# A change to a kernel

A Trainium2 kernel in raw Bass. Each change is traced through the code before it is run; then its result is given, and at the end why.

## The inputs

The reference program's inputs, by name, type and shape:

~~~text
x: float32 [1024, 512]
src: int32 [17408]
dst: int32 [17408]
L0_gnn_weight: float32 [512, 512]
L0_gnn_bias: float32 [512]
L0_ffn_gate_w: float32 [512, 16]
L0_ffn_gate_b: float32 [16]
L0_ffn_w1: float32 [16, 512, 1024]
L0_ffn_b1: float32 [16, 1024]
L0_ffn_w2: float32 [16, 1024, 512]
L0_ffn_b2: float32 [16, 512]
L0_ffn_gamma: float32 [16, 512]
L0_ffn_beta: float32 [16, 512]
L1_gnn_gate_W: float32 [512, 4]
L1_gnn_gate_b: float32 [4]
L1_gnn_Wl: float32 [4, 2, 512, 512]
L1_gnn_bl: float32 [4, 2, 512]
L1_gnn_Wr: float32 [4, 2, 512, 512]
L1_ffn_controller: float32 [512, 16, 4]
L1_ffn_f1: float32 [512, 16, 4, 32]
L1_ffn_f2: float32 [16, 4, 32, 512]
~~~

## The kernel

This version passes the check below. Parts that the changes do not touch are left out, as marked.

~~~python
from contextlib import ExitStack
import concourse.bass as bass
import concourse.mybir as mybir
P = 128
ALU = mybir.AluOpType
ACT = mybir.ActivationFunctionType
AX = mybir.AxisListType
F32 = mybir.dt.float32
F16 = mybir.dt.float16
FR = mybir.dt.float32r
I32 = mybir.dt.int32
N, D = 1024, 512
TT, DC = N // P, D // P
LN_EPS = 1e-5
class Chain:
    def __init__(self, sem):
        self.eng, self.sem, self.n = None, sem, 0
    def on(self, eng):
        self.eng = eng
        return self
    def __call__(self, ins):
        self.n += 1
        ins.then_inc(self.sem, 1)
        self.eng.wait_ge(self.sem, self.n)
class Kit:
    def __init__(self, nc, ctx):
        self.nc = nc
        self.semaphores = set()
        self.dve_chain = Chain(self.sem(ctx, "dve_own"))
        self.pool_chain = Chain(self.sem(ctx, "pool_own"))
    def sb(self, ctx, name, shape, dt=F32):
        return ctx.enter_context(self.nc.sbuf_tensor(name, shape, dt))
    def ps(self, ctx, name, shape, dt=F32):
        return ctx.enter_context(self.nc.psum_tensor(name, shape, dt))
    def sem(self, ctx, name):
        handle = ctx.enter_context(self.nc.semaphore(name))
        assert handle.num not in self.semaphores
        self.semaphores.add(handle.num)
        return handle
def rsqrt_steps(dve, step, out, var, eps, half, tmp):
    step(dve.tensor_scalar(half, var, eps, None, ALU.add))
    dve.tensor_scalar(tmp.bitcast(I32), half.bitcast(I32), 1, None, ALU.logical_shift_right)
    step(dve.tensor_scalar(half, half, -0.5, None, ALU.mult))
    step(dve.tensor_scalar(out.bitcast(I32), tmp.bitcast(I32), -1.0, float(0x5F3759DF), ALU.mult, ALU.add))
    for _ in range(3):
        if len(out.shape) == 2 and out.shape[1] == 1:
            step(dve.tensor_scalar(tmp, out, out, half, ALU.mult, ALU.mult))
        else:
            step(dve.tensor_tensor(tmp, out, out, ALU.mult))
            step(dve.tensor_tensor(tmp, tmp, half, ALU.mult))
        step(dve.scalar_tensor_tensor(out, tmp, 1.5, out, ALU.add, ALU.mult))
def row_stats(dve, st, t):
    return dve.bn_stats(st.stats[:, t, :], st.x[:, t, :])
def norm_stats(dve, step, st):
    for t in range(TT):
        ins = dve.bn_aggr(st.mv[:, t, :], st.stats[:, t, :])
    step(ins)
    step(dve.tensor_copy(st.var[:, :], st.mv[:, :, 1]))
    rsqrt_steps(dve, step, st.rstd[:, :], st.var[:, :], LN_EPS, st.half[:, :], st.tmp[:, :])
def norm_tile(dve, st, xn, t):
    return dve.tensor_scalar(xn[:, t, :], st.x[:, t, :], st.mv[:, t, 0:1], st.rstd[:, t:t + 1],
                             ALU.subtract, ALU.mult)
def product(pe, ps, left, right, n, start, stop, **kw):
    terms = [(a, b, i) for i in range(n) for a, b in ((0, 0), (0, 1), (1, 0))]
    for u, (a, b, i) in enumerate(terms):
        ins = pe.matmul(ps, left(a, i), right(b, i), start=start and u == 0, stop=stop and u == len(terms) - 1, **kw)
    return ins
E = 17408
EC = E // P
G = 5
ECP = EC + 2 * G
WD = 64
NW = N // WD
WN = WD * TT
CODE = 8
LB = 8
VISITS = 2 * G
GROUPS = -(-EC // G)
EXTRA = (GROUPS - 2) * NW
COUNT_MAX = 4095
class Persistent:
    def __init__(self, kit, ctx, graph_ctx):
# ... lines 83 to 95 left out
        self.rest_dram = kit.nc.dram_tensor("rest_dram", (P, TT, N), F32, kind="Internal").ap()
def turn_tile(pe, ps, st, t, xn_ready, xnT_ready, xnT_turned):
    pe.wait_ge(xn_ready, t + 1)
    if t >= 2:
        pe.wait_ge(xnT_ready, t - 1)
    for c in range(DC):
        ins = pe.transpose(ps[:, t % 2, c * P:(c + 1) * P], st.xn[:, t, c * P:(c + 1) * P], st.ident[:, :])
    ins.then_inc(xnT_turned, 1)
def take_tile(act, ps, st, t, xnT_ready, xnT_turned):
    act.wait_ge(xnT_turned, t + 1)
    act.activation(st.xnT[:, :, t * P:(t + 1) * P], ps[:, t % 2, :].rearrange("p (c m) -> p c m", m=P), ACT.Copy
                   ).then_inc(xnT_ready, 1)
def stage_graph(kit, st, x, src, dst, weight, bias):
    nc = kit.nc
    with ExitStack() as ctx:
# ... lines 111 to 182 left out
        with nc.Block() as block:
# ... lines 184 to 220 left out
            def _(dve):
# ... lines 222 to 294 left out
                with dve.Fori(0, extras) as i:
                    chunk = dve.value_load(extra_c[0:1, bass.ds(i, 1)], min_val=0, max_val=EC)
                    w = dve.value_load(extra_w[0:1, bass.ds(i, 1)], min_val=0, max_val=NW - 1)
                    for k in range(G):
                        dve.wait_ge(slots_free, i * G + (k + 1))
                        dve.tensor_scalar(hot_code[:, k, :], iota_16[:, :], ends[:, 1, bass.ds(chunk + k, 1)],
                                          shift[:, bass.ds(w, 1)], ALU.subtract, ALU.is_equal).then_inc(slots_full, 1)
                    dve.wait_ge(slots_free, i * G + 2 * G)
                    dve.tensor_tensor(exact[:, :, bass.ds(w * WD, WD)], exact[:, :, bass.ds(w * WD, WD)],
                                      ps_c[:, 0, :].rearrange("p (d h) -> p h d", h=TT), ALU.add
                                      ).then_inc(extra_taken, 1)
                def take_window(w):
                    dve.wait_ge(slots_free, extras * G + (w * VISITS + VISITS + G))
                    dve.tensor_tensor(exact[:, :, w * WD:(w + 1) * WD], exact[:, :, w * WD:(w + 1) * WD],
                                      ps_c[:, w % 2, :].rearrange("p (d h) -> p h d", h=TT), ALU.add
                                      ).then_inc(window_taken, 1)
                for w in range(NW):
# ... lines 312 to 314 left out
                    for i in range(VISITS):
                        dve.wait_ge(slots_free, extras * G + (w * VISITS + i + 1))
                        dve.tensor_scalar(hot_code[:, i % G, :], iota_16[:, :], ends[:, 1, bass.ds(first + i, 1)],
                                          float(-WN * w), ALU.subtract, ALU.is_equal).then_inc(slots_full, 1)
                    if w >= 1:
                        take_window(w - 1)
# ... lines 321 to 330 left out
                rsqrt_steps(dve, step, dinv[:, :], deg[:, :], 1.0, st.half[:, :], st.tmp[:, :])
                dve.nop().then_inc(dinv_ready, 1)
                dve.wait_ge(h_ready, TT)
                for t in range(TT):
# ... lines 335 to 356 left out
                with dve.If(dve.value_load(st.many[0:1, 0:1], min_val=0, max_val=1)):
                    for i in range(2 * TT):
# ... lines 359 to 362 left out
                        dve.tensor_tensor(rest[:, i % 2, :], exact[:, s, half], st.countT[:, s, half].bitcast(F32),
                                          ALU.subtract).then_inc(rest_ready, 1)
            @block.tensor
            def _(pe):
# ... lines 367 to 381 left out
                def weigh(m, c):
                    pe.wait_ge(xnT_ready, m + 1)
                    ins = pe.matmul(ps_m[:, m % 4, :], st.xnT[:, c, m * P:(m + 1) * P], wgt[:, c, :],
                                    start=c == 0, stop=c == DC - 1)
                    if c == DC - 1:
                        ins.then_inc(h_done, 1)
                def turn_count(t):
                    for half in range(2):
                        if t >= 1:
                            pe.wait_ge(turned_taken, t)
                        else:
                            pe.wait_ge(xnT_ready, TT)
                        for j in range(4):
                            ins = pe.transpose(ps_t[:, half, j * P:(j + 1) * P],
                                               exact[:, 4 * half + j, t * P:(t + 1) * P], st.ident[:, :])
                        ins.then_inc(turned, 1)
                pe.nop().then_inc(slots_free, G)
                pe.wait_ge(w_in, 32)
                pe.wait_ge(consts, 2)
                pe.wait_ge(table_ready, 1)
                def low_hot(chunk, i):
                    return hot_lo[:, bass.ds(chunk + i, 1), :].rearrange("p o m -> p (o m)")
                extras = pe.value_load(most[0:1, 0:1], min_val=1, max_val=EXTRA)
                low = pe.value_load(most[0:1, 1:2], min_val=1, max_val=EC // LB)
                pe.nop().then_inc(extra_taken, 1)
                with pe.Fori(0, extras) as i:
                    chunk = pe.value_load(extra_c[0:1, bass.ds(i, 1)], min_val=0, max_val=EC)
# ... lines 409 to 458 left out
                def low_hots(k):
                    for i in range(LB):
                        c = k * LB + i
                        ins = act.activation(away[:, k % 2, i, :], iota_16[:, 0:P], ACT.Abs, bias=ends[:, 0, c:c + 1])
                    ins.then_inc(away_ready, 1)
                    act.wait_ge(away_ready, k + 1)
                    act.activation(hot_lo[:, k * LB:(k + 1) * LB, :], away[:, k % 2, :, :], ACT.Relu,
                                   bias=1.0, scale=-1.0).then_inc(lo_ready, 1)
# ... lines 467 to 473 left out
                def take_h(m):
                    act.wait_ge(h_done, m + 1)
                    act.activation(h[:, m, :], ps_m[:, m % 4, :], ACT.Copy).then_inc(h_ready, 1)
                def take_sign(t):
                    for half in range(2):
                        act.wait_ge(turned, 2 * t + half + 1)
                        ins = act.activation(sign[:, t, half * 512:(half + 1) * 512], ps_t[:, half, :], ACT.Sign)
                    ins.then_inc(sign_ready, 1)
                    for half in range(2):
                        ins = act.activation(ps_t[:, half, :], ps_t[:, half, :], ACT.Copy,
                                             accum_out=deg_half[:, half, t:t + 1])
                    ins.then_inc(turned_taken, 1)
# ... lines 486 to 501 left out
EX, F, TOPK = 16, 1024, 2
FC = F // P
MAXT = N * TOPK // P + EX - 1
LISTS = 32
STEPS = 11
W2Q = 4
class LoopChain:
    def __init__(self, eng, sem, start):
        self.eng, self.sem, self.start, self.n = eng, sem, start, 0
    def __call__(self, ins):
        self.n += 1
        ins.then_inc(self.sem, 1)
        self.eng.wait_ge(self.sem, self.start + self.n)
def stage_moe(kit, st, gate_w, gate_b, w1, b1, w2, b2, gamma, beta):
    nc = kit.nc
    xn_dram = nc.dram_tensor("xn_dram", (N, D), F32, kind="Internal").ap()
    y_dram = nc.dram_tensor("y_dram", ((MAXT + 2) * P, D), F32, kind="Internal").ap()
    with ExitStack() as outer:
# ... lines 520 to 534 left out
        def load_w1(sp, e, b):
            sp.dma_start(w1_sb[:, b, :, :], w1[bass.ds(e, 1)].rearrange("e (c p) f -> p (e c) f", p=P)
                         ).then_inc(w1_in[b], 16)
            for i, v in enumerate((b2, gamma, beta)):
                sp.dma_start(affine[:, b, i, :], v[bass.ds(e, 1)].rearrange("e d -> (e d)").partition_broadcast(P)
                             ).then_inc(affine_in[b], 16)
        def load_w2(sp, e):
            sp.dma_start(w2_sb[:, :, :], w2[bass.ds(e, 1)].rearrange("e (f p) d -> p (e f) d", p=P)
                         ).then_inc(w2_in, 16)
        with ExitStack() as ctx:
# ... lines 545 to 555 left out
            before = sb("before", [P, P])
            score = sb("score", [P, TT, EX])
            best = sb("best", [P, TT, 8])
            which = sb("which", [P, TT, 8], mybir.dt.uint32)
# ... lines 560 to 591 left out
            with nc.Block() as block:
# ... lines 593 to 608 left out
                def _(pool):
                    step = kit.pool_chain.on(pool)
                    pool.iota(iota_i[:, :], pattern=[[1, P]], base=0, channel_multiplier=0)
                    pool.iota(node_i[:, :], pattern=[[P, TT]], base=0, channel_multiplier=1)
                    step(pool.memset(before[:, :], 1.0))
                    pool.affine_select(out=before[:, :], in_=before[:, :], compare_op=ALU.is_ge, fill=0.0,
                                       base=-1, pattern=[[1, P]], channel_multiplier=-1).then_inc(consts, 1)
                    pool.wait_ge(xn_stored, 16)
                    pool.wait_ge(listed_ready, 1)
                    pool.indirect_dma_start(out=rows[:, :], out_offset=None, in_=xn_dram,
                                            in_offset=bass.IndirectOffsetOnAxis(ap=rowlist[:, 0:1], axis=0)
                                            ).then_inc(rows_in, 16)
                @block.vector
                def _(dve):
                    step = kit.dve_chain.on(dve)
                    norm_stats(dve, step, st)
                    for t in range(TT):
# ... lines 626 to 637 left out
                    for t in range(TT):
                        dve.max_index(which[:, t, :], best[:, t, :], score[:, t, :])
                    dve.tensor_tensor(gap[:, :], best[:, :, 1], best[:, :, 0], ALU.subtract).then_inc(gap_ready, 1)
                    dve.wait_ge(gap_ready, 1)
                    step(dve.tensor_copy(which_f[:, :, :], which[:, :, 0:TOPK]))
# ... lines 643 to 665 left out
                    step(dve.tensor_tensor_scan(upto[:, :], st.ones[:, 0:EX], tiles[:, :], 0.0, ALU.mult, ALU.add))
                    step(dve.tensor_tensor(start[:, :], upto[:, :], tiles[:, :], ALU.subtract))
                    dve.tensor_copy(table[0:1, 0, :], tiles[0:1, :])
                    dve.tensor_copy(table[0:1, 1, :], start[0:1, :])
# ... lines 670 to 724 left out
                def _(act):
                    for t in range(TT):
                        take_tile(act, ps_t, st, t, xnT_ready, xnT_turned)
                    for q in range(2):
                        act.wait_ge(scored_T, q + 1)
                        act.activation(scoreT[:, q * 512:(q + 1) * 512], ps_q[:, q, :], ACT.Copy
                                       ).then_inc(scoreT_ready, 1)
                    act.wait_ge(gap_ready, 1)
                    act.activation(ratio[:, :], gap[:, :], ACT.Exp).then_inc(ratio_ready, 1)
        with ExitStack() as ctx:
# ... lines 735 to 741 left out
            y = sb("y", [P, D])
            y_norm = sb("y_norm", [P, D])
            y_out = sb("y_out", [P, D])
            zeros = sb("zeros", [P, D])
            stat = sb("stat", [P, 6])
            mean = sb("mean", [P, 2])
            rs = sb("rs", [P, 3])
            ps_x = kit.ps(ctx, "ps_x", [P, DC, P])
            ps_h = kit.ps(ctx, "ps_h", [P, FC, P])
# ... lines 751 to 755 left out
            y_done, y_taken = sem("y_done"), sem("y_taken")
            y_normed, y_scaled = sem("y_normed"), sem("y_scaled")
            y_ready, y_stored = sem("y_ready"), sem("y_stored")
            own = sem("own3")
            zeros_ready, zeros_stored = sem("zeros_ready"), sem("zeros_stored")
            def expert(eng, pair, b, of_first=None):
                e = pair * 2 + b
                if of_first is None:
                    before = eng.value_load(table[0:1, 1, bass.ds(e, 1)], min_val=0, max_val=MAXT - 1)
                else:
                    before = (of_first[2] + of_first[1]).with_bounds(min_val=0, max_val=MAXT - 1)
                tiles = eng.value_load(table[0:1, 0, bass.ds(e, 1)], min_val=1, max_val=TT)
                return e, tiles, before
            with nc.Block() as block:
                @block.sync
                def _(sp):
                    sp.wait_ge(w2_ready, W2Q)
                    load_w2(sp, 1)
                    with sp.Fori(0, EX // 2 - 1) as pair:
                        this = None
                        for b in range(2):
                            this = e, tiles, before = expert(sp, pair, b, this)
                            sp.wait_ge(w2_ready, (e + 2) * W2Q)
                            load_w2(sp, e + 2)
                            sp.wait_ge(y_ready, before + tiles + 1)
                            load_w1(sp, e + 2, b)
                    _, n, before = expert(sp, EX // 2 - 1, 1)
                    sp.wait_ge(zeros_ready, 1)
                    with sp.Fori(0, before * -1 - n + (MAXT + 1)) as i:
                        tile = (before + n + 1 + i).with_bounds(min_val=0, max_val=MAXT + 1)
                        sp.dma_start(y_dram[bass.ds(tile * P, P), :], zeros[:, :]).then_inc(zeros_stored, 16)
                        sp.wait_ge(zeros_stored, (i + 1) * 16)
                @block.gpsimd
                def _(pool):
                    def gather():
                        pool.indirect_dma_start(out=rows[:, :], out_offset=None, in_=xn_dram,
                                                in_offset=bass.IndirectOffsetOnAxis(ap=index[:, :], axis=0)
                                                ).then_inc(rows_in, 16)
                    def gather_and_scale(g, pair, b):
                        pool.wait_ge(rows_turned, g + 2)
                        following = (g + 2).with_bounds(min_val=0, max_val=LISTS + 1)
                        pool.tensor_copy(index[:, :], rowlist[:, bass.ds(following, 1)]).then_inc(index_ready, 1)
                        pool.wait_ge(index_ready, 1)
                        pool.wait_ge(index_ready, g + 2)
                        gather()
                        pool.wait_ge(affine_in[b], (pair + 1) * 48)
                        pool.wait_ge(y_normed, g + 1)
                        pool.wait_ge(y_stored, (g + 1) * 16)
                        pool.tensor_tensor(y_out[:, :], y_norm[:, :], affine[:, b, 1, :], ALU.mult
                                           ).then_inc(y_scaled, 1)
                        pool.wait_ge(y_scaled, g + 1)
                        pool.tensor_tensor(y_out[:, :], y_out[:, :], affine[:, b, 2, :], ALU.add
                                           ).then_inc(y_ready, 1)
                        pool.wait_ge(y_ready, g + 2)
                    pool.wait_ge(rows_turned, 1)
                    pool.tensor_copy(index[:, :], rowlist[:, 1:2]).then_inc(index_ready, 1)
                    pool.wait_ge(index_ready, 1)
                    gather()
                    pool.memset(y_out[:, :], 0.0).then_inc(y_ready, 1)
                    with pool.Fori(0, EX // 2) as pair:
                        this = None
                        for b in range(2):
                            this = _, tiles, before = expert(pool, pair, b, this)
                            with pool.Fori(0, tiles) as j:
                                gather_and_scale(before + j, pair, b)
                    last = pool.value_load(table[0:1, 1, EX - 1:EX], min_val=0, max_val=MAXT - 1)
                    n = pool.value_load(table[0:1, 0, EX - 1:EX], min_val=1, max_val=TT)
                    pool.wait_ge(rows_in, (last + n + 2) * 16)
                    pool.tensor_tensor(y_norm[:, 0:1], affine[:, 1, 1, 0:1], affine[:, 1, 1, 0:1], ALU.mult)
                @block.tensor
                def _(pe):
                    def turn(g):
                        pe.wait_ge(rows_in, (g + 1) * 16)
                        for c in range(DC):
                            ins = pe.transpose(ps_x[:, c, :], rows[:, c * P:(c + 1) * P], st.ident[:, :])
                        ins.then_inc(rows_turned, 1)
                    turn(0)
                    with pe.Fori(0, EX // 2) as pair:
                        this = None
                        for b in range(2):
                            this = _, tiles, before = expert(pe, pair, b, this)
                            with pe.Fori(0, tiles) as j:
                                g = before + j
                                pe.wait_ge(w1_in[b], (pair + 1) * 16)
                                pe.wait_ge(rowsT_ready, g + 1)
                                for f in range(FC):
                                    if f % 4 == 0:
                                        pe.wait_ge(h_taken, (g + 1) * 2 + (f // 4 - 1))
                                    for c in range(DC):
                                        ins = pe.matmul(ps_h[:, f, :], w1_sb[:, b, c, f * P:(f + 1) * P],
# ... lines 846 to 858 left out
                def _(act):
                    def take_rows(g):
                        act.wait_ge(rows_turned, g + 1)
                        act.activation(rowsT[:, :, :], ps_x[:, :, :], ACT.Copy).then_inc(rowsT_ready, 1)
                    def store(g):
                        act.wait_ge(y_ready, g + 1)
                        act.dma_start(y_dram[bass.ds(g * P, P), :], y_out[:, :]).then_inc(y_stored, 16)
                    def split_w2(number, b):
                        act.wait_ge(w2_in, number * 16)
                        for i in range(W2Q):
                            part = slice(i * FC // W2Q, (i + 1) * FC // W2Q)
                            act.activation(w2_hl[:, b, 0, part, :], w2_sb[:, part, :], ACT.Copy).then_inc(w2_high, 1)
                    act.nop().then_inc(h_taken, 2)
                    take_rows(0)
                    split_w2(1, 0)
                    with act.Fori(0, EX // 2) as pair:
                        this = None
                        for b in range(2):
                            this = e, tiles, before = expert(act, pair, b, this)
                            with act.Fori(0, tiles) as j:
                                g = (before + j).with_bounds(min_val=0, max_val=MAXT - 1)
                                for f in range(FC):
                                    if f % 4 == 0:
                                        act.wait_ge(h_done, g * 2 + (f // 4 + 1))
                                        act.wait_ge(y_done, g + 1)
                                    ins = act.activation(hT[:, f, :], ps_h[:, f, :], ACT.Gelu,
                                                         bias=b1T[:, bass.ds(e * FC + f, 1)])
                                    if f % 4 == 3:
                                        ins.then_inc(h_taken, 1)
                                        act.wait_ge(h_taken, g * 2 + (f // 4 + 3))
                                        act.activation(hT_hl[:, 0, f - 3:f + 1, :], hT[:, f - 3:f + 1, :], ACT.Copy
                                                       ).then_inc(h_high, 1)
                                take_rows(g + 1)
                                store(g)
                                with act.If(act.value_load(first[0:1, bass.ds(g, 1)], min_val=0, max_val=1)):
                                    split_w2(e + 2, 1 - b)
                    _, n, last = expert(act, EX // 2 - 1, 1)
                    store((last + n).with_bounds(min_val=1, max_val=MAXT))
                    act.wait_ge(y_stored, (last + n + 1) * 16)
                    act.activation(hT[:, 0, 0:1], hT[:, 0, 0:1], ACT.Copy)
                @block.vector
                def _(dve):
                    dve.memset(zeros[:, :], 0.0).then_inc(zeros_ready, 1)
                    def split_w2(number, b):
                        for i in range(W2Q):
                            part = slice(i * FC // W2Q, (i + 1) * FC // W2Q)
                            dve.wait_ge(w2_high, number * W2Q + (i + 1 - W2Q))
                            dve.tensor_tensor(w2_hl[:, b, 1, part, :], w2_sb[:, part, :],
                                              w2_hl[:, b, 0, part, :].bitcast(F32), ALU.subtract).then_inc(w2_ready, 1)
                    split_w2(1, 0)
                    dve.nop().then_inc(y_taken, 1)
                    dve.nop().then_inc(y_done, 1)
                    with dve.Fori(0, EX // 2) as pair:
                        this = None
                        for b in range(2):
                            this = e, tiles, before = expert(dve, pair, b, this)
                            with dve.Fori(0, tiles) as j:
                                g = (before + j).with_bounds(min_val=0, max_val=MAXT - 1)
                                for i in range(2):
                                    dve.wait_ge(h_high, g * 2 + (i + 1))
                                    half = slice(i * 4, i * 4 + 4)
                                    dve.tensor_tensor(hT_hl[:, 1, half, :], hT[:, half, :],
                                                      hT_hl[:, 0, half, :].bitcast(F32), ALU.subtract
                                                      ).then_inc(hT_ready, 1)
                                with dve.If(dve.value_load(first[0:1, bass.ds(g, 1)], min_val=0, max_val=1)):
                                    split_w2(e + 2, 1 - b)
                                step = LoopChain(dve, own, g * STEPS)
                                dve.wait_ge(affine_in[b], (pair + 1) * 48)
                                dve.wait_ge(y_done, g + 2)
                                ins = dve.tensor_tensor(y[:, :], ps_y[:, :], affine[:, b, 0, :], ALU.add)
                                ins.then_inc(y_taken, 1)
                                dve.wait_ge(y_taken, g + 2)
                                step(dve.bn_stats(stat[:, :], y[:, :]))
                                dve.memset(rs[:, 0:1], 0.0)
                                step(dve.bn_aggr(mean[:, :], stat[:, :]))
                                rsqrt_steps(dve, step, rs[:, 0:1], mean[:, 1:2], LN_EPS, rs[:, 1:2], rs[:, 2:3])
                                dve.wait_ge(y_ready, g + 1)
                                dve.tensor_scalar(y_norm[:, :], y[:, :], mean[:, 0:1], rs[:, 0:1],
                                                  ALU.subtract, ALU.mult).then_inc(y_normed, 1)
                                dve.wait_ge(y_normed, g + 1)
                                assert step.n == STEPS
        with ExitStack() as ctx:
            sem = lambda n: kit.sem(ctx, n)
            taken = kit.sb(ctx, "taken", [P, TOPK, TT, D])
            rows_in = [sem(f"rows_in4_{i}") for i in range(TT // 2)]
            with nc.Block() as block:
                @block.gpsimd
                def _(pool):
                    for t in range(TT):
                        for k in range(TOPK):
                            pool.indirect_dma_start(out=taken[:, k, t, :], out_offset=None, in_=y_dram,
                                                    in_offset=bass.IndirectOffsetOnAxis(
                                                        ap=place[:, k, t:t + 1], axis=0)).then_inc(rows_in[t // 2], 16)
                @block.vector
                def _(dve):
                    step = kit.dve_chain.on(dve)
                    for t in range(TT):
                        dve.wait_ge(rows_in[t // 2], 64)
                        for k in range(TOPK):
                            step(dve.scalar_tensor_tensor(st.x[:, t, :], taken[:, k, t, :], weight[:, t, k:k + 1],
                                                          st.x[:, t, :], ALU.mult, ALU.add))
                        row_stats(dve, st, t)
GX, LAYERS = 4, 2
HQ = 4
def sum_rows(pe, ps, st, rows, t, many, rest, rest_in, rest_used, number, ready=None):
    for s in range(TT):
        if ready is not None:
            pe.wait_ge(ready, s + 1)
        if s == TT - 1:
            with pe.If(many):
                pe.wait_ge(rest_in, number * 16)
                for r in range(TT):
                    for part in range(2):
                        ins = pe.matmul(ps, rest[:, r, :], rows[:, part, r, :], start=False, stop=False,
                                        skip_group_check=True)
                ins.then_inc(rest_used, 1)
        for part in range(2):
            ins = pe.matmul(ps, st.countT[:, s, t * P:(t + 1) * P], rows[:, part, s, :],
                            start=s == 0 and part == 0, stop=s == TT - 1 and part == 1, skip_group_check=True)
    return ins
def load_rest(pool, st, rest, rest_in, rest_used, tiles, steps):
    many = pool.value_load(st.many[0:1, 0:1], min_val=0, max_val=1)
    with pool.If(many):
        with pool.Fori(0, steps) as step:
            with pool.Fori(0, tiles) as t:
                pool.wait_ge(rest_used, step * tiles + t + 1)
                pool.dma_start(rest[:, :, :].bitcast(F32), st.rest_dram[:, :, bass.ds(t * P, P)]).then_inc(rest_in, 16)
                pool.wait_ge(rest_in, (step * tiles + t + 1) * 16)
def stage_sage(kit, st, gate_w, gate_b, wl, bl, wr):
    nc = kit.nc
    hT_dram = nc.dram_tensor("hT_dram", (GX, 2, D, N), F32, kind="Internal").ap()
# ... lines 990 to 1003 left out
        def load_first(sp, e, b):
            for i, m in enumerate((wl, wr)):
                sp.dma_start(w[:, b, i, :, :], m[bass.ds(e, 1), 0, :, :].rearrange("e (c p) n -> p (e c) n", p=P)
                             ).then_inc(w1_in[b], 16)
        def load_h(sp, hT, e, q):
            for a in range(2):
                sp.dma_start(hT(q)[:, a, :, :].bitcast(F32),
                             hT_dram[bass.ds(e, 1), a, :, q * N // HQ:(q + 1) * N // HQ]
                             .rearrange("e (c p) n -> p (e c) n", p=P)).then_inc(h_in[q], 16)
# ... lines 1013 to 1019 left out
def load_second(sp, w, w_in, wl, wr, e):
    for i, m in enumerate((wl, wr)):
        sp.dma_start(w[:, i, :, :], m[bass.ds(e, 1), 1, :, :].rearrange("e (c p) n -> p (e c) n", p=P)
                     ).then_inc(w_in, 16)
def sage_inputs(kit, st, gate_w, gate_b, bl, prob, inv, bias, rest, xnT, meanT, xn, load_first, w1_in):
    nc = kit.nc
    with ExitStack() as ctx:
        sb = lambda *a: kit.sb(ctx, *a)
        sem = lambda n: kit.sem(ctx, n)
        xn_hl = sb("xn_hl", [P, 2, TT, D], FR)
        mean = sb("mean5", [P, 2, D])
        gw = sb("gw5", [P, DC, GX])
        gw_hl = sb("gw_hl5", [P, 2, DC, GX], FR)
# ... lines 1033 to 1046 left out
        TURNS = [("xn", 0)] + [u for t in range(1, TT) for u in (("xn", t), ("mean", t - 1))] + [("mean", TT - 1)]
        with nc.Block() as block:
            @block.sync
            def _(sp):
                sp.dma_start(gw[:, :, :], gate_w.rearrange("(c p) e -> p c e", p=P)).then_inc(loaded, 16)
                sp.dma_start(gb[:, :], gate_b.partition_broadcast(P)).then_inc(loaded, 16)
                sp.dma_start(bias_rows[:, :], bl.rearrange("e l (c p) -> (e l c) p", p=P)).then_inc(loaded, 16)
                for b in range(2):
                    load_first(sp, b, b)
                for b in range(2):
                    sp.wait_ge(w1_in[b], 32)
            @block.gpsimd
            def _(pool):
                load_rest(pool, st, rest, rest_in, rest_used, TT, 1)
            @block.vector
            def _(dve):
                step = kit.dve_chain.on(dve)
                norm_stats(dve, step, st)
                for t in range(TT):
                    norm_tile(dve, st, xn, t).then_inc(xn_ready, 1)
                for t in range(TT):
                    dve.wait_ge(high_ready, t + 1)
                    dve.tensor_tensor(xn_hl[:, 1, t, :], xn[:, t, :], xn_hl[:, 0, t, :].bitcast(F32), ALU.subtract
                                      ).then_inc(low_ready, 1)
                dve.wait_ge(gw_high, 1)
                dve.tensor_tensor(gw_hl[:, 1, :, :], gw[:, :, :], gw_hl[:, 0, :, :].bitcast(F32), ALU.subtract
                                  ).then_inc(gw_ready, 1)
                step(dve.tensor_scalar(inv[:, :], st.deg_in[:, :], 1.0, None, ALU.max))
                step(dve.reciprocal(inv[:, :], inv[:, :]))
                step(dve.scalar_tensor_tensor(inv[:, :], st.deg_in[:, :], 0.0, inv[:, :], ALU.is_gt, ALU.mult))
                for t in range(TT + 1):
                    if t < TT:
                        dve.wait_ge(sum_done, t + 1)
                        if t >= 2:
                            dve.wait_ge(turned, TURNS.index(("mean", t - 2)) + 1)
                        dve.tensor_scalar(mean[:, t % 2, :], ps_a[:, t % 2, :], inv[:, t:t + 1], None, ALU.mult
                                          ).then_inc(mean_ready, 1)
                    for what, tile in ((("xn", t),) if t < TT else ()) + ((("mean", t - 1),) if t >= 1 else ()):
                        i, out = TURNS.index((what, tile)), {"xn": xnT, "mean": meanT}[what]
                        dve.wait_ge(turned_high, i + 1)
                        dve.tensor_tensor(out[:, 1, :, tile * P:(tile + 1) * P], ps_t[:, i % 2, :, :],
                                          out[:, 0, :, tile * P:(tile + 1) * P].bitcast(F32), ALU.subtract
                                          ).then_inc(turned_low, 1)
                dve.wait_ge(bias_turned, 1)
# ... lines 1091 to 1096 left out
            def _(pe):
                def turn(what, t):
                    i = TURNS.index((what, t))
                    if i >= 2:
                        pe.wait_ge(turned_low, i - 1)
                    for c in range(DC):
                        rows = xn[:, t, c * P:(c + 1) * P] if what == "xn" else mean[:, t % 2, c * P:(c + 1) * P]
                        ins = pe.transpose(ps_t[:, i % 2, c, :], rows, st.ident[:, :])
                    ins.then_inc(turned, 1)
# ... lines 1106 to 1108 left out
                pe.transpose(ps_b[:, :], bias_rows[:, :], st.ident[0:n, 0:n]).then_inc(bias_turned, 1)
                pe.nop().then_inc(rest_used, 1)
                for t in range(TT + 1):
                    if t < TT:
# ... lines 1113 to 1117 left out
                    if t >= 1:
# ... lines 1119 to 1125 left out
                        pe.wait_ge(mean_ready, t)
                        turn("mean", t - 1)
            @block.scalar
            def _(act):
                for t in range(TT):
                    act.wait_ge(xn_ready, t + 1)
                    act.activation(xn_hl[:, 0, t, :], xn[:, t, :], ACT.Copy).then_inc(high_ready, 1)
                    if t == TT - 1:
                        act.wait_ge(loaded, 48)
                        act.activation(gw_hl[:, 0, :, :], gw[:, :, :], ACT.Copy).then_inc(gw_high, 1)
                for i, (what, t) in enumerate(TURNS):
                    out = {"xn": xnT, "mean": meanT}[what]
                    act.wait_ge(turned, i + 1)
                    act.activation(out[:, 0, :, t * P:(t + 1) * P], ps_t[:, i % 2, :, :], ACT.Copy
                                   ).then_inc(turned_high, 1)
def sage_first_layers(kit, st, wl, wr, prob, gate, bias, xnT, meanT, w, load, w_in, w2_in, hT_dram,
                      hT_first, load_h, stored):
    nc = kit.nc
    PAIRS = GX // 2
    UNITS = [(b, j) for b in range(2) for j in range(DC)]
    def over_pairs(eng, body):
        with eng.Fori(0, PAIRS - 1) as pair:
            body(pair, False)
        body(PAIRS - 1, True)
    with ExitStack() as ctx:
# ... lines 1151 to 1159 left out
        which = sb("which5", [P, TT, 8], mybir.dt.uint32)
# ... lines 1161 to 1168 left out
        with nc.Block() as block:
            @block.sync
            def _(sp):
                def store(pair, b, j):
                    u = (pair * 2 + b) * DC + j
                    sp.wait_ge(low, u * 2 + 4)
                    sp.dma_start(hT_dram[bass.ds(pair * 2 + b, 1), :, j * P:(j + 1) * P, :]
                                 .rearrange("e a p n -> p (e a) n"), h_hl[:, j % 2, :, :].bitcast(F32)
                                 ).then_inc(stored[j % 2], 16)
# ... lines 1178 to 1194 left out
            def _(pool):
                pool.iota(iota_i[:, :], pattern=[[1, GX]], base=0, channel_multiplier=0).then_inc(consts, 1)
            @block.scalar
            def _(act):
                def split_w(pair, b, j):
                    if j == 0:
                        act.wait_ge(w_in[b], (pair + 1) * 32)
                    act.wait_ge(done, ((pair * 2 + b) * DC + j) * 2 + 1)
                    act.activation(w_hl[:, j % 2, 0, :, :, :].rearrange("p i c m -> p (i c) m"),
                                   w[:, b, :, :, j * P:(j + 1) * P].rearrange("p i c m -> p (i c) m"),
                                   ACT.Copy).then_inc(w_high, 1)
                def relu(pair, b, j):
                    u = (pair * 2 + b) * DC + j
                    for q in range(2):
# ... lines 1209 to 1216 left out
                        act.activation(h_hl[:, j % 2, 0, q * 512:(q + 1) * 512], h[:, q, :], ACT.Copy
                                       ).then_inc(high, 1)
                def body(pair, last):
                    act.activation(bias_now[:, :], bias[:, bass.ds(pair * (2 * LAYERS * DC), 2 * LAYERS * DC)],
                                   ACT.Copy).then_inc(bias_moved, 1)
                    act.wait_ge(bias_moved, pair + 1)
                    for b, j in UNITS:
                        if (b, j) != UNITS[-1]:
                            split_w(pair, *UNITS[b * DC + j + 1])
                        elif not last:
                            split_w(pair + 1, 0, 0)
                        if last and b == 1 and j == 0:
                            act.wait_ge(logits, 1)
                            act.activation(prob[:, :, 0:GX], prob[:, :, 0:GX], ACT.Exp).then_inc(exp_done, 1)
                        relu(pair, b, j)
                for slot in range(2):
                    act.nop().then_inc(stored[slot], 16)
                split_w(0, 0, 0)
                over_pairs(act, body)
            @block.vector
            def _(dve):
                def split_w(u, b, j):
                    dve.wait_ge(w_high, u + 1)
                    dve.tensor_tensor(w_hl[:, j % 2, 1, :, :, :].rearrange("p i c m -> p (i c) m"),
                                      w[:, b, :, :, j * P:(j + 1) * P].rearrange("p i c m -> p (i c) m"),
                                      w_hl[:, j % 2, 0, :, :, :].rearrange("p i c m -> p (i c) m")
                                      .bitcast(F32), ALU.subtract).then_inc(w_ready, 1)
                def softmax(step):
                    step(dve.tensor_copy(iota[:, :], iota_i[:, :]))
                    step(dve.tensor_reduce(peak[:, :], prob[:, :, 0:GX], AX.X, ALU.max))
                    dve.tensor_tensor(prob[:, :, 0:GX], prob[:, :, 0:GX],
                                      peak[:, :].unsqueeze(2).broadcast_to([P, TT, GX]), ALU.subtract
                                      ).then_inc(logits, 1)
                def choose(step):
# ... lines 1251 to 1261 left out
                    for k in range(TOPK):
# ... lines 1263 to 1267 left out
                        else:
                            step(dve.tensor_tensor(pick[:, :, :], pick[:, :, :], prob[:, :, 0:GX], ALU.mult))
                            step(dve.tensor_tensor(gate[:, :, :], gate[:, :, :], pick[:, :, :], ALU.add))
                def body(pair, last):
                    for b, j in UNITS:
                        u = (pair * 2 + b) * DC + j
                        if (b, j) != UNITS[-1]:
                            split_w(u + 1, *UNITS[b * DC + j + 1])
                        elif not last:
                            split_w(u + 1, 0, 0)
                        for q in range(2):
                            dve.wait_ge(high, u * 2 + (q + 1))
                            half = h_hl[:, j % 2, :, q * 512:(q + 1) * 512]
                            dve.tensor_tensor(half[:, 1, :], h[:, q, :], half[:, 0, :].bitcast(F32),
                                              ALU.subtract).then_inc(low, 1)
                        if last and b == 0 and j == 2:
                            dve.wait_ge(consts, 1)
# ... lines 1285 to 1288 left out
                step = kit.dve_chain.on(dve)
                dve.nop().then_inc(low, 2)
                split_w(0, 0, 0)
                over_pairs(dve, body)
            @block.tensor
            def _(pe):
                pe.nop().then_inc(done, 3)
                pe.nop().then_inc(relued, 4)
                def body(pair, last):
                    for b, j in UNITS:
                        u = (pair * 2 + b) * DC + j
                        pe.wait_ge(w_ready, u + 1)
                        for q in range(2):
                            pe.wait_ge(relued, u * 2 + (q + 1))
                            product(pe, ps[:, (2 * j + q) % 4, :],
                                    lambda a, i: w_hl[:, j % 2, a, i // DC, i % DC, :],
                                    lambda a, i: (meanT, xnT)[i // DC][:, a, i % DC, q * 512:(q + 1) * 512],
                                    2 * DC, True, True).then_inc(done, 1)
                over_pairs(pe, body)
def sage_second_layers(kit, st, wl, wr, bl, gate, inv, rest, w, w_in, hT_first, load_h, h_in, stored):
    nc = kit.nc
    with ExitStack() as ctx:
# ... lines 1311 to 1326 left out
        def over_experts(eng, body):
            with eng.Fori(0, GX - 1) as e:
                body(e, False)
            body(GX - 1, True)
        with nc.Block() as block:
            @block.sync
            def _(sp):
                def load_bias(e, b):
                    sp.dma_start(bias[:, b, :], bl[bass.ds(e, 1), 1, :].rearrange("e d -> (e d)")
                                 .partition_broadcast(P)).then_inc(bias_in, 16)
# ... lines 1337 to 1350 left out
            def _(pool):
                load_rest(pool, st, rest, rest_in, rest_used, TT, GX)
            @block.scalar
            def _(act):
                def split_w(number, i):
                    act.wait_ge(w_in, number)
                    act.activation(w_hl[:, i, 0, :, :], w[:, i, :, :], ACT.Copy).then_inc(w_high, 1)
                split_w(32, 0)
                def body(e, last):
                    for t in range(TT):
                        act.wait_ge(hw_done, e * TT + (t + 1))
# ... lines 1362 to 1373 left out
            def _(dve):
                def split_w(number, i):
                    dve.wait_ge(w_high, number)
                    dve.tensor_tensor(w_hl[:, i, 1, :, :], w[:, i, :, :], w_hl[:, i, 0, :, :].bitcast(F32),
                                      ALU.subtract).then_inc(w_ready, 1)
                split_w(1, 0)
                dve.nop().then_inc(r_taken, 2)
                def body(e, last):
                    step = LoopChain(dve, own, e * (2 * TT))
                    def add(t):
                        dve.wait_ge(relued, e * TT + (t + 1))
                        step(dve.tensor_tensor(st.x[:, t, :], st.x[:, t, :], z[:, t % 2, :], ALU.add))
                        if last:
                            row_stats(dve, st, t)
                    for t in range(TT):
                        dve.wait_ge(hw_high, e * TT + (t + 1))
                        dve.tensor_tensor(hw[:, 1, t, :], ps_w[:, t % 2, :], hw[:, 0, t, :].bitcast(F32),
                                          ALU.subtract).then_inc(hw_ready, 1)
                        if t == 0:
                            split_w(e * 2 + 2, 1)
                    for t in range(TT):
# ... lines 1395 to 1400 left out
                        dve.wait_ge(z_ready, e * TT + (t + 1))
                        dve.nop().then_inc(r_taken, 1)
                        if t >= 1:
                            add(t - 1)
# ... lines 1405 to 1410 left out
            def _(pe):
                many = pe.value_load(st.many[0:1, 0:1], min_val=0, max_val=1)
                pe.nop().then_inc(rest_used, 1)
                pe.nop().then_inc(hw_ready, 2)
                def body(e, last):
                    TQ = TT // HQ
# ... lines 1417 to 1435 left out
TG, SE, SF = 16, 64, 32
NG = N // TG
GT = P // TG
QC = SE * SF // P
TIE = 1e-6
QB = 4
QQ = QC // QB
GS = GT * 4
# ... lines 1444 to 1493 left out
            def _(sp):
                sp.dma_start(ctl[:, :, :], controller.rearrange("(c p) e s -> p c (e s)", p=P)).then_inc(loaded, 16)
                sp.dma_start(f1_sb[:, :, :], f1.rearrange("(c p) e s f -> p c (e s f)", p=P)).then_inc(f_in, 16)
                sp.wait_ge(taken_done, TT * DC)
                sp.dma_start(f2_sb[:, :, :], f2.rearrange("e s f d -> (e s f) d")
                             .rearrange("(q p) d -> p q d", p=P)).then_inc(f2_in, 16)
                for t in range(TT):
                    sp.wait_ge(out_ready, t + 1)
                    sp.dma_start(out[t * P:(t + 1) * P, :], st.x[:, t, :]).then_inc(out_stored, 16)
                sp.wait_ge(out_stored, TT * 16)
# ... lines 1504 to 1630 left out
                def spend(t):
                    for q in range(QQ):
                        if t == 0:
                            pe.wait_ge(hidden_ready, q + 1)
                            pe.wait_ge(f2_in, 16)
                        else:
                            pe.wait_ge(z_ready, (t - 1) * QQ + q + 1)
                        for b in range(QB):
                            ins = pe.matmul(ps_w[b * GS:(b + 1) * GS, q, :], hidden[:, q * QB + b, t, :],
                                            f2_sb[:, q * QB + b, :], start=True, stop=True,
                                            tile_position=(0, b * GS), skip_group_check=True)
                        ins.then_inc(z_done, 1)
# ... lines 1643 to 1683 left out
def gnn_ffn_kernel(nc, x, src, dst, weights, out):
    with ExitStack() as ctx:
        kit = Kit(nc, ctx)
        with ExitStack() as graph_ctx:
            st = Persistent(kit, ctx, graph_ctx)
            stage_graph(kit, st, x, src, dst, *weights[0:2])
            stage_moe(kit, st, *weights[2:10])
            stage_sage(kit, st, *weights[10:15])
        stage_sets(kit, st, *weights[15:18], out)
_INS = ["x", "src", "dst", "L0_gnn_weight", "L0_gnn_bias", "L0_ffn_gate_w", "L0_ffn_gate_b", "L0_ffn_w1", "L0_ffn_b1",
        "L0_ffn_w2", "L0_ffn_b2", "L0_ffn_gamma", "L0_ffn_beta", "L1_gnn_gate_W", "L1_gnn_gate_b", "L1_gnn_Wl",
        "L1_gnn_bl", "L1_gnn_Wr", "L1_ffn_controller", "L1_ffn_f1", "L1_ffn_f2"]
def kernel(**inputs):
# ... lines 1697 to 1701 left out
    for name in _INS:
        a = np.ascontiguousarray(inputs[name])
        arrays[f"in_{name}"] = a
        args.append(nc.dram_tensor(f"in_{name}", a.shape, mybir.dt.from_np(a.dtype), kind="ExternalInput").ap())
    out = nc.dram_tensor("out_0", (N, D), F32, kind="ExternalOutput").ap()
# ... lines 1707 to 1710 left out
~~~

## The check

Each version is built for the chip and then run in the instruction-level simulator with its race detector on. The run must end, and the outputs must be finite and agree with the reference within bounds. A version can fail by a data race, a semaphore race, a deadlock, NaN or inf, wrong values, a read of memory that it has not written, or a refusal by the build. The simulator fills memory that was never written with NaN and refuses most reads of bytes that still belong to an earlier tile.

## Change 1, to the kernel above

~~~diff
--- before.py
+++ after.py
@@ -799,11 +799,11 @@
                         pool.wait_ge(index_ready, g + 2)
                         gather()
                         pool.wait_ge(affine_in[b], (pair + 1) * 48)
-                        pool.wait_ge(y_normed, g + 1)
+                        pool.wait_ge(y_normed, g + 2)
                         pool.wait_ge(y_stored, (g + 1) * 16)
                         pool.tensor_tensor(y_out[:, :], y_norm[:, :], affine[:, b, 1, :], ALU.mult
                                            ).then_inc(y_scaled, 1)
-                        pool.wait_ge(y_scaled, g + 1)
+                        pool.wait_ge(y_scaled, g + 3)
                         pool.tensor_tensor(y_out[:, :], y_out[:, :], affine[:, b, 2, :], ALU.add
                                            ).then_inc(y_ready, 1)
                         pool.wait_ge(y_ready, g + 2)
@@ -908,6 +908,14 @@
                     split_w2(1, 0)
                     dve.nop().then_inc(y_taken, 1)
                     dve.nop().then_inc(y_done, 1)
+                    dve.nop().then_inc(y_scaled, 2)
+                    def norm():
+                        return dve.tensor_scalar(y_norm[:, :], y[:, :], mean[:, 0:1], rs[:, 0:1],
+                                                 ALU.subtract, ALU.mult).then_inc(y_normed, 1)
+                    step = kit.dve_chain.on(dve)
+                    dve.memset(mean[:, :], 0.0)
+                    dve.memset(rs[:, :], 0.0)
+                    step(dve.memset(y[:, :], 0.0))
                     with dve.Fori(0, EX // 2) as pair:
                         this = None
                         for b in range(2):
@@ -920,6 +928,9 @@
                                     dve.tensor_tensor(hT_hl[:, 1, half, :], hT[:, half, :],
                                                       hT_hl[:, 0, half, :].bitcast(F32), ALU.subtract
                                                       ).then_inc(hT_ready, 1)
+                                    if i == 0:
+                                        dve.wait_ge(y_scaled, g + 1)
+                                        norm()
                                 with dve.If(dve.value_load(first[0:1, bass.ds(g, 1)], min_val=0, max_val=1)):
                                     split_w2(e + 2, 1 - b)
                                 step = LoopChain(dve, own, g * STEPS)
@@ -932,11 +943,10 @@
                                 dve.memset(rs[:, 0:1], 0.0)
                                 step(dve.bn_aggr(mean[:, :], stat[:, :]))
                                 rsqrt_steps(dve, step, rs[:, 0:1], mean[:, 1:2], LN_EPS, rs[:, 1:2], rs[:, 2:3])
-                                dve.wait_ge(y_ready, g + 1)
-                                dve.tensor_scalar(y_norm[:, :], y[:, :], mean[:, 0:1], rs[:, 0:1],
-                                                  ALU.subtract, ALU.mult).then_inc(y_normed, 1)
-                                dve.wait_ge(y_normed, g + 1)
                                 assert step.n == STEPS
+                    _, n, last = expert(dve, EX // 2 - 1, 1)
+                    dve.wait_ge(y_scaled, last + n + 1)
+                    norm()
         with ExitStack() as ctx:
             sem = lambda n: kit.sem(ctx, n)
             taken = kit.sb(ctx, "taken", [P, TOPK, TT, D])
~~~

### Trace

1. The hunks, in order.
   - Pool, `gather_and_scale`: the `y_normed` threshold goes from g+1 to g+2, and the self-wait on `y_scaled` from g+1 to g+3.
   - Vector prologue: a nop adds 2 to `y_scaled`. `norm()` is defined. `mean`, `rs` and `y` are memset, the last through `kit.dve_chain`.
   - Vector tile loop: after the i == 0 low-half subtract, `wait_ge(y_scaled, g + 1)` and `norm()` are added.
   - Vector tile tail: the `y_ready` wait, the normalising op and the self-wait on `y_normed` are removed.
   - After the loop: `expert(...)`, a wait `y_scaled >= last + n + 1`, and a final `norm()`.

2. Which tile each norm carries. Trip g now runs norm number g+1 before `y` is rewritten.
   - g=0: norm 1 uses the memset values.
   - g=1: norm 2 uses tile 0's `y`, `mean` and `rs`.
   - g=7: norm 8 carries tile 6.
   - With T = last + n tiles, trip T-1 runs norm T for tile T-2, and the final call is norm T+1 for tile T-1.
   - Pool tile g waits for g+2, which is exactly the norm carrying tile g. At g = T-1 it needs T+1, the total produced. The dummy result is never consumed.

3. Counts of `y_scaled`. It starts with 2 from the nop, and each pool multiply adds 1.
   - Pool tile 0 gives 3 and waits for 0+3. Tile 7 gives 10 and waits for 10. The self-wait still covers the `y_out` read-after-write on the Pool engine.
   - Vector trips 0 and 1 wait for 1 and 2, met by the nop. Trip 2 waits for 3, so tile 0 has been multiplied before norm 3 overwrites `y_norm`.
   - Trip g needs g-1 multiplies, tiles 0..g-2, and `y_norm` then holds tile g-2. The final wait T+1 means T-1 multiplies, through tile T-2. All overwrites of `y_norm` are held off.

4. Can the two sources of `y_scaled` be confused? The pool's first increment follows `y_normed >= 2`, which the Vector engine reaches only after its own nop. So the value is 0, then 2, then climbs by pool increments alone. The trip 0 and 1 waits cannot be met by a pool increment in place of the nop. `y_normed` has a single incrementing engine, and the Trainium skill gives that queue as strict FIFO, so the lost self-wait leaves its count unambiguous.

5. Which hazards did the removed self-wait on `y_normed` cover? Norm reads `y`, `mean` and `rs`.
   - The next `y` write follows `wait_ge(y_done, g + 2)`. Its visible partner is the PE's y product, which consumes `hT_ready`; the i=1 subtract queued behind norm increments that semaphore. The PE lines are left out at 846-858. The write also stands behind norm in the same in-order queue, which by itself is no wait, and the skill states that a next Vector op does not start until the pipe empties. The skill's warning there concerns a read after a write.
   - `dve.memset(rs[:, 0:1], 0.0)` and `bn_aggr` into `mean` come after `wait_ge(y_taken, g + 2)`, whose increment belongs to an instruction behind norm.
   - Two successive norms write `y_norm`, with the whole awaited chain of 11 steps between them.

6. Read-after-write for the moved norm. `y` was waited through `y_taken`, `mean` through `step(bn_aggr)`, and `rs[:, 0:1]` through the last stepped `scalar_tensor_tensor`. For trip 0, `step(dve.memset(y...))` waits on the last of three FIFO memsets, so the earlier two have ended. Every byte norm reads is written: y=0, mean=0, rs=0 give a finite 0. `LoopChain` still counts 2 + 3 + 6 = 11 = STEPS, as norm was never a step. The prologue use of `kit.dve_chain` is outside every loop, so its Python count stays equal to the semaphore.

7. The lost `y_ready` wait. It kept norm g from overwriting `y_norm` while pool tile g-1 still used it; step 3 supplies that. The Vector engine touches no `y_out`. The pool still waits `y_stored >= (g + 1) * 16` before writing `y_out`, and the store waits `y_ready >= g + 1`.

8. Does the later norm form a cycle with the activation engine's store? `store(g)` waits for y_ready g+1, meaning pool tile g-1. That tile needs norm g+1, in Vector trip g, behind `h_high >= g*2+1`. The activation engine issues that high copy earlier in the same trip, before `take_rows` and `store(g)`. The norm also needs pool tile g-2, whose norm was in trip g-1. No cycle.

9. Does the `If` close one? The Vector `split_w2` waits for `w2_high`, produced in the activation engine's `If`, which follows `store(g)`. Store needs norm g+1. Norm is placed under `if i == 0`, before the Vector `If`, so it is already issued. Placed after the `If`, it would have hung.

10. Expert boundary. The last tile g of expert e is now finished only by trip g+1, the first tile of e+1. That trip needs w1 of e+1, in the other buffer. `load_w1(sp, e + 2, b)` for it was released by `y_ready` of expert e-1's last tile, which needs only the first tile of e. For e=1: expert 2's weights wait on expert 0's last tile, finished during expert 1's first tile with expert 1's initially loaded weights. The w2 load precedes the `y_ready` wait in the sync loop: `load_w2(e + 2)` needs `w2_ready >= (e+2)*4`, the split in e's first tile, and that split needs the previous load, already issued. The chain advances.

11. Pool gathering. Gathers stand before the norm wait. Trip g-1 of the pool starts once tile g-2 is ready, which needs Vector trip g-1, and its gather feeds `turn(g+1)`. The call to that turn inside PE trip g is among the left-out lines. From `rows_turned >= g + 2` in the pool and `take_rows(g + 1)`, it belongs to trip g, which depends on nothing later.

12. Buffer reuse on early release. `load_w1` and the affine reload wait for `y_ready >= before + tiles + 1`. That implies pool's final affine add of the expert, the norm before it, the Vector's `affine[:, b, 0]` add before that, and the PE's matmuls. Nothing of the expert reads b later, because deferred norm touches no affine.

13. Tail. Pool tile T-1 gets norm T+1, then raises `y_ready` to T+1, releasing `store(last + n)`. Norm T+1 waits on pool tile T-2, released by norm T. Pool's closing write to `y_norm[:, 0:1]` follows that last norm and its own multiply. The added `expert` call on Vector has the form the scalar block already builds, and all added operands are fp32 SBUF tiles starting at partition 0.

14. Weighing. No fault was found among races, counts or cycles. The riskiest new access is the norm write to `y_norm` one tile late against the pool's multiply; `dve.wait_ge(y_scaled, g + 1)` with the initial 2 closes it, and the placement before the `If` keeps progress. The remaining doubt lies in the left-out PE lines. The forecast is that this version passes.

Verdict before the run: it passes the check (chance of passing: 91 in 100).

### Result

The version passed the check.

## Why change 1 passed

A near version failed with a data race:

~~~text
RaceCondition: Single-core race (core 0)
WRITE(y_norm) without proper synchronization with prior op READ(y_norm) which is Pool instruction #116, but this WRITE is only synchronized with Pool instructions through #114.
Prior Instruction I-5921 :  PL TensorTensor wait:S[y_stored]>=R[Pool_tmp_5918] out=[dt.float32@y_out_set:[[512, 128], [1, 512]]] in=[dt.float32@y_norm_set:[[512, 128], [1, 512]], dt.float32@affine_set+512:[[3072, 128], [1, 512]]] op=AluOpType.mult  update:S[y_scaled]++1
[cut]
~~~

From that version to this one:

~~~diff
--- before.py
+++ after.py
@@ -945,4 +945,6 @@
                                 rsqrt_steps(dve, step, rs[:, 0:1], mean[:, 1:2], LN_EPS, rs[:, 1:2], rs[:, 2:3])
                                 assert step.n == STEPS
+                    _, n, last = expert(dve, EX // 2 - 1, 1)
+                    dve.wait_ge(y_scaled, last + n + 1)
                     norm()
         with ExitStack() as ctx:
~~~

`y_norm` is one buffer, and each `norm()` now runs one tile late. It could most easily break where a new norm overwrites a tile the Pool engine has not yet multiplied. `y_scaled` starts at 2, so the count is m + 2 after m multiplies.

In trip g, `dve.wait_ge(y_scaled, g + 1)` asks for g-1 multiplies, through tile g-2, which is the tile `y_norm` holds. With T = `last + n` tiles, trip T-1 waits only for T, that is for T-2 multiplies, tiles 0 to T-3. Norm T then puts tile T-2 in `y_norm`. The final norm, outside the loop, has no trip wait of its own. `dve.wait_ge(y_scaled, last + n + 1)` asks for T-1 multiplies, so tile T-2 has been read.

The near version lacks exactly that wait and its `expert` line. Its message names the pair: a WRITE of `y_norm` against the READ by I-5921, the Pool `mult` that updates `y_scaled`, with the write synchronized only through Pool instruction #114 while the read is #116. The writing instruction is cut from the message, but the two differing lines stand directly before the final `norm()` and every other norm is the same in the version that passed, so the write is the final `norm()`.

The rule comes from the message and the code: one engine's overwrite of a buffer that another engine reads must be ordered after the last reader, here by a wait for the count that the reader raises.

The trace in hindsight. The forecast was right. Step 3 decided it: "The final wait T+1 means T-1 multiplies, through tile T-2" recounts correctly, and the near version's race is what happens without that wait.

Step 5 is false as worded in "a next Vector op does not start until the pipe empties": the same skill page adds that a next op that is not held starts earlier. The pass shows only that the checker accepts the order of norm's reads of `y`, `mean` and `rs` before their rewrites; it does not settle the chip.

Steps 5 and 11 rested partly on left-out PE lines. The pass settles that the checked run neither raced nor deadlocked there. Step 9's "Placed after the `If`, it would have hung" is sound by the printed waits, but not run.

To carry over. When a loop's write into a single buffer is delayed by one trip, check the extra write after the loop separately: it too must be ordered after the buffer's last reader, here by its own wait, one count beyond the last trip's, on the semaphore raised by the buffer's reader.
